# A change to a kernel

A Trainium2 kernel in raw Bass. Each change is traced through the code before it is run; then its result is given, and at the end why.

## The inputs

The reference program's inputs, by name, type and shape:

~~~text
r_dense_features: float32 [512, 128]
ids: int32 [512, 26]
tbl_0: float32 [1000, 128]
tbl_1: float32 [12500, 128]
tbl_2: float32 [1250, 128]
tbl_3: float32 [1000, 128]
tbl_4: float32 [1000, 128]
tbl_5: float32 [1000, 128]
tbl_6: float32 [125000, 128]
tbl_7: float32 [1000, 128]
tbl_8: float32 [1250, 128]
tbl_9: float32 [12500, 128]
tbl_10: float32 [1250, 128]
tbl_11: float32 [1000, 128]
tbl_12: float32 [12500, 128]
tbl_13: float32 [12500, 128]
tbl_14: float32 [12500, 128]
tbl_15: float32 [1000, 128]
tbl_16: float32 [12500, 128]
tbl_17: float32 [1000, 128]
tbl_18: float32 [1000, 128]
tbl_19: float32 [1000, 128]
tbl_20: float32 [12500, 128]
tbl_21: float32 [1000, 128]
tbl_22: float32 [1250, 128]
tbl_23: float32 [1250, 128]
tbl_24: float32 [1250, 128]
tbl_25: float32 [1250, 128]
W_top1: float32 [607, 512]
b_top1: float32 [512]
W_top2: float32 [512, 256]
b_top2: float32 [256]
W_top3: float32 [256, 1]
~~~

## The kernel

This version passes the check below.

~~~python
import itertools
from contextlib import ExitStack
import concourse.bass as bass
from concourse import mybir
BATCH = 512
FEATURES = 26
DIM = 128
TILE = 128
TILES = BATCH // TILE
HIDDEN1 = 512
HIDDEN2 = 256
SLOT_PITCH = 32
ONEHOT_TABLES = [0, 3, 4, 5, 7, 11, 15, 17, 18, 19, 21]
ONEHOT_ROWS = 1000
ROW_CHUNKS = 8
ROW_PARTS = ONEHOT_ROWS // ROW_CHUNKS
ROW_PIECES = [(0, 112), (112, ROW_PARTS)]
TABLE_BUFFERS = 3
ID_ROWS = 32
IDS_AHEAD = 2
SLOTS = FEATURES + 1
GATHERED_TABLES = [f for f in range(FEATURES) if f not in ONEHOT_TABLES]
N_ONEHOT = len(ONEHOT_TABLES)
N_GATHERED = len(GATHERED_TABLES)
DENSE_SLOT = N_ONEHOT
FIRST_GATHERED_SLOT = N_ONEHOT + 1
SLOT_FEATURE = ONEHOT_TABLES + [FEATURES] + GATHERED_TABLES
PAIR_CHUNKS = 4
BIAS_ROW = SLOTS
FULL_COPIES = [(0, 0, 4, 1), (1, 0, 23, 1), (2, 0, 8, 1), (3, 0, 0, 1)]
PAIR_COPIES = [(q, c, a, step, PAIR_CHUNKS, SLOTS if q == 0 else SLOT_PITCH) for q, c, a, step in FULL_COPIES]
PAIR_COPIES += [(1, 0, 8, 1, 4, 12), (2, 0, 19, 3, 1, 23), (0, 0, 16, 1, 3, 18), (2, 1, 20, 1, 3, 22)]
PAIR_COPIES += [(3, 0, 12, 1, 4, 16), (2, 0, 3, 1, 4, 8), (0, 0, 0, 2, 2, 3)]
def dlrm_tower(nc, gather_ids, onehot_ids, spread, tables, dense_t, w_pairs, w_dense, small, w2, identity,
               out):
    F32, I32 = mybir.dt.float32, mybir.dt.int32
    F16, F32R = mybir.dt.float16, mybir.dt.float32r
    ALU, ACT = mybir.AluOpType, mybir.ActivationFunctionType
    BATCH_T = 4
    BATCHES = -(-N_GATHERED // BATCH_T)
    BATCH_SIZE = [min(BATCH_T, N_GATHERED - BATCH_T * b) for b in range(BATCHES)]
    QUARTER = TILE // 4
    GATHERS_AHEAD, GATHERS_PER_TABLE = 5, 3
    LATER_GATHERS = GATHERS_AHEAD + GATHERS_PER_TABLE * (N_ONEHOT + 1)
    HELD_BY_DOTS, HELD_BY_BATCH, HELD_BY_LAYER1 = {42: 1, 51: 2}, {46: 10, 48: 11, 53: 12}, {55: 1, 57: 2}
    WARMING = 22
    WARMING_BETWEEN = 6
    CHUNKS1 = HIDDEN1 // 128
    CHUNKS2 = HIDDEN2 // 128
    ctx = ExitStack()
    with ctx:
        def sb(name, shape, dt=F32):
            return ctx.enter_context(nc.sbuf_tensor(name, shape, dt))
        def pb(name, shape):
            return ctx.enter_context(nc.psum_tensor(name, shape, F32))
        def sem(name):
            return ctx.enter_context(nc.semaphore(name))
        gather_idx = sb("gather_idx", [128, TILES, N_GATHERED], I32)
        rows = sb("rows", [128, 2, N_GATHERED, DIM])
        embT = sb("embT", [128, BATCH, SLOT_PITCH])
        pairs = sb("pairs", [128, 2, PAIR_CHUNKS, TILE])
        ident = sb("ident", [128, 128])
        ids_i = sb("ids_i", [ID_ROWS, BATCH], I32)
        ids_f = sb("ids_f", [128, BATCH], F16)
        spread_f = sb("spread_f", [128, N_ONEHOT * ROW_PARTS], F16)
        ids_h = sb("ids_h", [ROW_PARTS, N_ONEHOT, BATCH], F16)
        warmed = sb("warmed", [128, 128], F16)
        zeros = sb("zeros", [128, 128], F16)
        table = sb("table", [ROW_PARTS, TABLE_BUFFERS, ROW_CHUNKS, DIM])
        high = sb("high", [ROW_PARTS, 2, ROW_CHUNKS, DIM], F32R)
        low = sb("low", [ROW_PARTS, 2, ROW_CHUNKS, DIM], F32R)
        onehot = sb("onehot", [ROW_PARTS, 2, ROW_CHUNKS, BATCH], F32R)
        denseT = sb("denseT", [128, BATCH])
        wp = sb("wp", [128, PAIR_CHUNKS, HIDDEN1])
        wd = sb("wd", [128, 2, HIDDEN1])
        w2s = sb("w2s", [128, CHUNKS1, HIDDEN2])
        smalls = sb("smalls", [128, 2 * CHUNKS2])
        b2s, w3s = smalls[:, 0:CHUNKS2], smalls[:, CHUNKS2:2 * CHUNKS2]
        h1 = sb("h1", [128, 2, CHUNKS1, TILE])
        h2 = sb("h2", [128, 2, CHUNKS2, TILE])
        y = sb("y", [1, BATCH])
        turned = pb("turned", [128, BATCH_T, TILE])
        dots = pb("dots", [128, QUARTER, 2 * SLOT_PITCH])
        hidden = [pb(f"hidden{i}", [128, CHUNKS1, TILE]) for i in range(2)]
        last_layers = pb("last_layers", [128, 512])
        HALF_BATCH = BATCH // 2
        banks = [dots[:, 8 * i:8 * (i + 1), :].rearrange("p a b -> p (a b)") for i in range(4)]
        selected, relative = banks[0:2], banks[2:4]
        late = {N_ONEHOT - 2: last_layers[:, 0:HALF_BATCH],
                N_ONEHOT - 1: hidden[1][:, 0:2, :].rearrange("p a b -> p (a b)")}
        def hidden_block(t, m):
            if t == TILES - 1 and m >= CHUNKS1 // 2:
                return turned[:, m, :]
            return hidden[t % 2][:, m, :]
        gather_ids_loaded = sem("gather_ids_loaded")
        ident_loaded = sem("ident_loaded")
        spread_loaded = sem("spread_loaded")
        onehot_ids_loaded = sem("onehot_ids_loaded")
        first_loaded = [sem(f"first_loaded{i}") for i in range(2)]
        table_loaded = [sem(f"table_loaded{i}") for i in range(TABLE_BUFFERS)]
        mlp_loaded = sem("mlp_loaded")
        dense_loaded = sem("dense_loaded")
        gathered = [[sem(f"gathered{i}_{b}") for b in range(BATCHES)] for i in range(2)]
        zeros_ready = sem("zeros_ready")
        ids_padded = sem("ids_padded")
        spread_padded = sem("spread_padded")
        ids_converted = sem("ids_converted")
        ids_spread = sem("ids_spread")
        ids_relative = sem("ids_relative")
        high_ready = sem("high_ready")
        low_ready = sem("low_ready")
        onehot_ready = sem("onehot_ready")
        table_selected = sem("table_selected")
        table_placed = sem("table_placed")
        dense_placed = sem("dense_placed")
        weights_added = sem("weights_added")
        transposed = sem("transposed")
        batch_placed = [sem("batch_placed_act"), sem("batch_placed_dve")]
        pairs_filled = sem("pairs_filled")
        pads_zeroed = sem("pads_zeroed")
        dots_done = sem("dots_done")
        pairs_copied = [sem("pairs_copied_act"), sem("pairs_copied_dve")]
        layer1_done = sem("layer1_done")
        h1_ready = sem("h1_ready")
        layer2_done = sem("layer2_done")
        h2_ready = [sem("h2_ready_act"), sem("h2_ready_dve")]
        layer3_done = sem("layer3_done")
        y_ready = sem("y_ready")
        stored = sem("stored")
        HALF = ROW_CHUNKS // 2
        def parts(i):
            return [(0, HALF), (HALF, ROW_CHUNKS)] if i == 0 else [(0, ROW_CHUNKS)]
        def highs_to(i, chunk):
            return sum(len(parts(n)) for n in range(i)) + sum(first <= chunk for first, _ in parts(i))
        def lows_to(i, chunk):
            return 2 * i + 1 + chunk // HALF
        def loads_of(i):
            return i // TABLE_BUFFERS + (i % TABLE_BUFFERS > 0)
        NAMES = {"T": "table", "D": "dots", "C": "copies", "B": "batch", "P": "dense", "L": "layer1", "R": "relu1",
                 "M": "layer2", "Y": "layer3", "W": "warming"}
        STEPS = [(NAMES[w[0]], *map(int, w[1:].split("."))) for w in """
            T0 T1 B0.0 T2 B0.1 T3 B0.2 T4 B0.3 T5 B1.0 T6 T7 B1.1 T8 B1.2 T9.0 B1.3 T9.1 T9.2
            T10.0 B2.0 T9.3 T9.4 D0 C0.0 T10.1 T10.2 T10.3 T10.4 C0.1 P0 B2.1 P1 W14 B2.2
            D1 C1.0 B2.3 L0.0 L0.1 R0 C1.1 B3.0 M0 Y0
            D2 C2.0 B3.1 L1.0 L1.1 R1 C2.1 P2 B3.2 M1 B3.3 Y1
            D3 C3.0 L2.0 L2.1 R2 C3.1 P3 M2
            L3.0 Y2 L3.1 R3 M3 Y3""".split()]
        PLACERS = [0, 0, 0, 0, 0, 0, 0, 0, 1, 0, 1, 0, 1, 0, 1, 1]
        APART = 2 * BATCHES + 2
        def batch_no(t, b):
            return t * BATCHES + b
        def batch_placer(n):
            return PLACERS[n]
        def placed_by(engine, n):
            return sum(batch_placer(b) == engine for b in range(n))
        MLP_LOADS = [(smalls[:, :], small), (wd[:, :, :], w_dense), (w2s[:, :, :], w2)]
        MLP_LOADS += [(wp[:, c:last, :], w_pairs[:, c:last, :]) for c, last in ((0, 2), (2, PAIR_CHUNKS))]
        MLP_LOADED = 16 * len(MLP_LOADS)
        block = ctx.enter_context(nc.Block())
        @block.sync
        def _(sp):
            def load_rows(i, first, last, done):
                rows_of_part = tables[ONEHOT_TABLES[i]][:, :].rearrange("(p c) d -> p c d", c=ROW_CHUNKS)
                for a, b in ROW_PIECES:
                    sp.dma_start(table[a:b, i % TABLE_BUFFERS, first:last, :], rows_of_part[a:b, first:last, :]
                                 ).then_inc(done, 16)
            def load_table(i):
                if i >= TABLE_BUFFERS:
                    sp.wait_ge(low_ready, lows_to(i - TABLE_BUFFERS, ROW_CHUNKS - 1))
                load_rows(i, 0, ROW_CHUNKS, table_loaded[i % TABLE_BUFFERS])
            def load_weights(n):
                dst, src = MLP_LOADS[n]
                sp.dma_start(dst, src).then_inc(mlp_loaded, 16)
            sp.dma_start(spread_f[0:ID_ROWS, :], spread).then_inc(spread_loaded, 16)
            for n, (first, last) in enumerate(parts(0)):
                load_rows(0, first, last, first_loaded[n])
            load_table(1)
            load_table(2)
            sp.dma_start(ident[:, :], identity).then_inc(ident_loaded, 16)
            load_table(3)
            load_table(4)
            sp.dma_start(denseT[:, :], dense_t).then_inc(dense_loaded, 16)
            load_table(5)
            for n in range(len(MLP_LOADS)):
                load_table(6 + n)
                load_weights(n)
            sp.wait_ge(y_ready, TILES)
            sp.dma_start(out, y[0:1, :]).then_inc(stored, 16)
            sp.wait_ge(stored, 16)
        @block.gpsimd
        def _(pool):
            for start, end in ((ID_ROWS, 64), (64, 128)):
                nc.gpsimd.memset(spread_f[start:end, :], 0.0).then_inc(spread_padded, 1)
            pool.wait_ge(gather_ids_loaded, 16)
            for t in range(TILES):
                for n in range(N_GATHERED):
                    b = n // BATCH_T
                    k = t * N_GATHERED + n
                    if GATHERS_AHEAD + GATHERS_PER_TABLE <= k < LATER_GATHERS:
                        pool.wait_ge(table_selected, (k - GATHERS_AHEAD) // GATHERS_PER_TABLE)
                    if k in HELD_BY_DOTS:
                        pool.wait_ge(dots_done, HELD_BY_DOTS[k])
                    if k in HELD_BY_BATCH:
                        pool.wait_ge(transposed, HELD_BY_BATCH[k])
                    if k in HELD_BY_LAYER1:
                        pool.wait_ge(layer1_done, HELD_BY_LAYER1[k])
                    if t >= 2 and n % BATCH_T == 0:
                        pool.wait_ge(transposed, batch_no(t - 2, b) + 1)
                    pool.indirect_dma_start(
                        out=rows[:, t % 2, n, :], out_offset=None, in_=tables[GATHERED_TABLES[n]][:, :],
                        in_offset=bass.IndirectOffsetOnAxis(ap=gather_idx[:, t, n:n + 1], axis=0),
                    ).then_inc(gathered[t % 2][b], 16)
        def transposes_of(n):
            return last_layers[:, :].rearrange("p (a b) -> p a b", a=BATCH_T) if n == APART else turned
        def place_batch(eng, copy, engine, t, b):
            eng.wait_ge(transposed, batch_no(t, b) + 1)
            n, s = BATCH_SIZE[b], FIRST_GATHERED_SLOT + BATCH_T * b
            copy(embT[:, t * TILE:(t + 1) * TILE, s:s + n].rearrange("p b s -> p s b"),
                 transposes_of(batch_no(t, b))[:, 0:n, :]).then_inc(batch_placed[engine], 1)
        COPIES = [[(j, copy) for j in quarters for copy in PAIR_COPIES[0:4]] +
                  [(j, copy) for copy in PAIR_COPIES[4:] for j in quarters] for quarters in ((0, 1), (2, 3))]
        ALL = 2 * len(PAIR_COPIES)
        def copy_dots(eng, copy, engine, t, i):
            if i == 0:
                eng.wait_ge(dots_done, t + 1)
                if t == 0:
                    eng.wait_ge(pairs_filled, 1)
                if t >= 2:
                    eng.wait_ge(layer1_done, 2 * (t - 1))
            for n in range(ALL * i // 2, ALL * (i + 1) // 2):
                j, (q, c, column, step, columns, height) = COPIES[engine][n]
                first = SLOTS * (j % 2) + column
                source = dots[32 * j:32 * j + height, :, first:first + step * (columns - 1) + 1:step]
                under = [k for k in range(n) if COPIES[engine][k][0] == j and COPIES[engine][k][1][0] == q]
                if under:
                    eng.wait_ge(pairs_copied[engine], ALL * t + under[-1] + 1)
                copy(pairs[32 * q:32 * q + height, t % 2, c:c + columns, QUARTER * j:QUARTER * (j + 1)],
                     source.rearrange("p g c -> p c g")).then_inc(pairs_copied[engine], 1)
        @block.scalar
        def _(act):
            def copy(dst, src):
                return nc.scalar.copy(dst, src)
            def relate_ids(i):
                act.wait_ge(ids_spread, i + 1)
                nc.scalar.copy(ids_h[:, i, :], relative[i % 2][0:ROW_PARTS, :]).then_inc(ids_relative, 1)
            def split_high(i):
                for n, (first, last) in enumerate(parts(i)):
                    if i == 0:
                        act.wait_ge(first_loaded[n], 16 * len(ROW_PIECES))
                    else:
                        act.wait_ge(table_loaded[i % TABLE_BUFFERS], 16 * len(ROW_PIECES) * loads_of(i))
                    if i >= 2:
                        act.wait_ge(table_selected, i - 1)
                    nc.scalar.copy(high[:, i % 2, first:last, :], table[:, i % TABLE_BUFFERS, first:last, :]
                                   ).then_inc(high_ready, 1)
            def step(kind, t, i=0):
                if kind == "table" and i == 0:
                    if t + IDS_AHEAD < N_ONEHOT:
                        relate_ids(t + IDS_AHEAD)
                    if t + 2 < N_ONEHOT:
                        split_high(t + 2)
                    act.wait_ge(table_selected, t + 1)
                    samples = slice(0, HALF_BATCH if t in late else BATCH)
                    nc.scalar.copy(embT[:, samples, t], selected[t % 2][:, samples]).then_inc(table_placed, 1)
                elif kind == "table" and i == 4:
                    act.wait_ge(table_selected, t + 1 + len(late))
                    nc.scalar.copy(embT[:, HALF_BATCH:BATCH, t], late[t]).then_inc(table_placed, 1)
                elif kind == "batch" and batch_placer(batch_no(t, i)) == 0:
                    place_batch(act, copy, 0, t, i)
                elif kind == "copies":
                    copy_dots(act, copy, 0, t, i)
                elif kind == "relu1":
                    for n in range(2):
                        act.wait_ge(layer1_done, 2 * (t + 1) if t < TILES - 1 else 2 * t + 1 + n)
                        blocks = slice(CHUNKS1 // 2 * n, CHUNKS1 // 2 * (n + 1))
                        bank = turned if t == TILES - 1 and n == 1 else hidden[t % 2]
                        nc.scalar.activation(h1[:, t % 2, blocks, :], bank[:, blocks, :], ACT.Relu
                                             ).then_inc(h1_ready, 1)
                elif kind == "layer2":
                    act.wait_ge(layer2_done, CHUNKS2 * t + 1)
                    nc.scalar.activation(h2[:, t % 2, 0, :], last_layers[:, 0:TILE], ACT.Relu,
                                         bias=b2s[:, 0:1]).then_inc(h2_ready[0], 1)
            act.dma_start(ids_i[:, :], onehot_ids).then_inc(onehot_ids_loaded, 16)
            act.dma_start(gather_idx[:, :, :], gather_ids).then_inc(gather_ids_loaded, 16)
            act.wait_ge(zeros_ready, 1)
            nc.scalar.activation(warmed[:, :], zeros[:, :], ACT.Identity)
            act.wait_ge(onehot_ids_loaded, 16)
            nc.scalar.copy(ids_f[0:ID_ROWS, :], ids_i[:, :]).then_inc(ids_converted, 1)
            relate_ids(0)
            split_high(0)
            relate_ids(1)
            split_high(1)
            for s in STEPS:
                step(*s)
        @block.vector
        def _(dve):
            def copy(dst, src):
                return nc.vector.tensor_copy(dst, src)
            def make_onehot(i, first, last):
                if i >= 2:
                    dve.wait_ge(table_selected, i - 1)
                dve.wait_ge(ids_relative, i + 1)
                for c in range(first, last):
                    nc.vector.tensor_scalar(onehot[:, i % 2, c, :], ids_h[:, i, :], float(c),
                                            None, ALU.is_equal).then_inc(onehot_ready, 1)
            def split_low(i, n):
                first, last = HALF * n, HALF * (n + 1)
                dve.wait_ge(high_ready, highs_to(i, first))
                if i >= 2:
                    dve.wait_ge(table_selected, i - 1)
                nc.vector.tensor_tensor(low[:, i % 2, first:last, :], table[:, i % TABLE_BUFFERS, first:last, :],
                                        high[:, i % 2, first:last, :].bitcast(F32), ALU.subtract
                                        ).then_inc(low_ready, 1)
            def step(kind, t, i=0):
                if kind == "table" and i == 0:
                    if t + 1 < N_ONEHOT:
                        make_onehot(t + 1, 0, 2)
                        split_low(t + 1, 0)
                        make_onehot(t + 1, 2, HALF + 1)
                        split_low(t + 1, 1)
                        make_onehot(t + 1, HALF + 1, ROW_CHUNKS)
                    if t == 2:
                        dve.wait_ge(dense_loaded, 16)
                        nc.vector.tensor_copy(embT[:, :, DENSE_SLOT].rearrange("p (a g u) -> p a u g", u=2, g=QUARTER),
                                              denseT[:, :].rearrange("p (a u g) -> p a u g", u=2, g=QUARTER)
                                              ).then_inc(dense_placed, 1)
                    if t + 1 == N_ONEHOT:
                        dve.wait_ge(mlp_loaded, MLP_LOADED)
                        nc.vector.tensor_tensor(wd[:, 0, :], wd[:, 0, :], wd[:, 1, :], ALU.add
                                                ).then_inc(weights_added, 1)
                        nc.vector.memset(pairs[0:32, :, :, :], 1.0).then_inc(pairs_filled, 1)
                elif kind == "batch" and batch_placer(batch_no(t, i)) == 1:
                    place_batch(dve, copy, 1, t, i)
                elif kind == "copies":
                    copy_dots(dve, copy, 1, t, i)
                elif kind == "layer2":
                    dve.wait_ge(layer2_done, CHUNKS2 * (t + 1))
                    nc.vector.tensor_scalar(h2[:, t % 2, 1, :], hidden[t % 2][:, 0, :], b2s[:, 1:2], 0.0,
                                            ALU.add, ALU.max).then_inc(h2_ready[1], 1)
                elif kind == "layer3":
                    dve.wait_ge(layer3_done, t + 1)
                    nc.vector.tensor_copy(y[0:1, t * TILE:(t + 1) * TILE], last_layers[0:1, TILE:2 * TILE]
                                          ).then_inc(y_ready, 1)
            nc.vector.memset(zeros[:, :], 0.0).then_inc(zeros_ready, 1)
            for first, last in ((ID_ROWS, 64), (64, 128)):
                nc.vector.memset(ids_f[first:last, :], 0.0).then_inc(ids_padded, 1)
            nc.vector.memset(embT[:, :, SLOTS:SLOT_PITCH], 0.0).then_inc(pads_zeroed, 1)
            for n in range(2):
                make_onehot(0, HALF * n, HALF * (n + 1))
                split_low(0, n)
            for s in STEPS:
                step(*s)
        @block.tensor
        def _(pe):
            def cols(m):
                return slice(128 * m, 128 * (m + 1))
            def spread_ids(i):
                if i == 0:
                    pe.wait_ge(ids_padded, 2)
                    pe.wait_ge(spread_padded, 2)
                    pe.wait_ge(spread_loaded, 16)
                    pe.wait_ge(ids_converted, 1)
                if i >= 2:
                    pe.wait_ge(ids_relative, i - 1)
                nc.tensor.matmul(relative[i % 2][0:ROW_PARTS, :], spread_f[:, ROW_PARTS * i:ROW_PARTS * (i + 1)],
                                 ids_f[:, :], start=True, stop=True
                                 ).then_inc(ids_spread, 1)
            def warm(count):
                for _ in range(count):
                    nc.tensor.matmul(last_layers[:, 0:128], zeros[:, :], zeros[:, :], start=True, stop=True)
            def step(kind, t, i=0):
                if kind == "warming":
                    pe.wait_ge(table_placed, N_ONEHOT + 1)
                    warm(t)
                elif kind == "table" and i == 0:
                    if t + IDS_AHEAD < N_ONEHOT:
                        spread_ids(t + IDS_AHEAD)
                    if t >= 2:
                        pe.wait_ge(table_placed, t - 1)
                    samples = slice(0, HALF_BATCH if t in late else BATCH)
                    for first, after in ((0, HALF), (HALF, ROW_CHUNKS)):
                        order = [(part, c) for c in range(first, after) for part in (high, low)]
                        if t == 0:
                            order = [(part, c) for part in (high, low) for c in range(first, after)]
                        for part, c in order:
                            if c == first and part is high:
                                pe.wait_ge(high_ready, highs_to(t, c))
                            if c == first and part is low:
                                pe.wait_ge(low_ready, lows_to(t, c))
                            if part is high:
                                pe.wait_ge(onehot_ready, t * ROW_CHUNKS + c + 1)
                            last = nc.tensor.matmul(selected[t % 2][:, samples], part[:, t % 2, c, :],
                                                    onehot[:, t % 2, c, samples],
                                                    start=(part is high and c == 0),
                                                    stop=(part is low and c == ROW_CHUNKS - 1))
                    last.then_inc(table_selected, 1)
                elif kind == "table":
                    for c in (2 * i - 2, 2 * i - 1):
                        for part in (high, low):
                            last = nc.tensor.matmul(late[t], part[:, t % 2, c, :],
                                                    onehot[:, t % 2, c, HALF_BATCH:BATCH],
                                                    start=(part is high and c == 0),
                                                    stop=(part is low and c == ROW_CHUNKS - 1))
                    if i == 4:
                        last.then_inc(table_selected, 1)
                elif kind == "batch":
                    n = batch_no(t, i)
                    if n == 0:
                        pe.wait_ge(ident_loaded, 16)
                    pe.wait_ge(gathered[t % 2][i], 16 * BATCH_SIZE[i] * (t // 2 + 1))
                    if n == APART:
                        pe.wait_ge(table_placed, N_ONEHOT + 1)
                    elif n >= 1:
                        previous = n - 2 if n == APART + 1 else n - 1
                        placer = batch_placer(previous)
                        pe.wait_ge(batch_placed[placer], placed_by(placer, previous + 1))
                    for m in range(BATCH_SIZE[i]):
                        last = nc.tensor.transpose(transposes_of(n)[:, m, :], rows[:, t % 2, BATCH_T * i + m, :],
                                                   ident[:, :])
                    last.then_inc(transposed, 1)
                elif kind == "dots":
                    for engine in range(2):
                        pe.wait_ge(batch_placed[engine], placed_by(engine, batch_no(t + 1, 0)))
                    if t == 0:
                        pe.wait_ge(pads_zeroed, 1)
                        pe.wait_ge(dense_placed, 1)
                        pe.wait_ge(ids_relative, N_ONEHOT)
                        pe.wait_ge(table_placed, N_ONEHOT)
                    if t == HALF_BATCH // TILE:
                        pe.wait_ge(table_placed, N_ONEHOT + len(late))
                    if t >= 1:
                        for engine in range(2):
                            pe.wait_ge(pairs_copied[engine], ALL * t)
                    for g in range(QUARTER):
                        for h in range(2):
                            s = t * TILE + 2 * (QUARTER * h + g)
                            last = nc.tensor.matmul(dots[64 * h:64 * (h + 1), g, 0:2 * SLOTS],
                                                    embT[:, s:s + 2, :].rearrange("p u s -> p (u s)"),
                                                    embT[:, s:s + 2, 0:SLOTS], start=True, stop=True)
                    last.then_inc(dots_done, 1)
                elif kind == "dense":
                    if t == 0:
                        pe.wait_ge(mlp_loaded, MLP_LOADED)
                        pe.wait_ge(weights_added, 1)
                    if t == 1:
                        pe.wait_ge(table_placed, N_ONEHOT + len(late))
                    if t >= 2:
                        pe.wait_ge(h2_ready[1], t - 1)
                    if t == TILES - 1:
                        for engine in range(2):
                            pe.wait_ge(batch_placed[engine], placed_by(engine, batch_no(TILES, 0)))
                    for m in range(CHUNKS1):
                        nc.tensor.matmul(hidden_block(t, m), wd[:, 0, cols(m)], denseT[:, t * TILE:(t + 1) * TILE],
                                         start=(m == 0 or t == TILES - 1 and m == CHUNKS1 // 2), stop=False,
                                         skip_group_check=True)
                elif kind == "layer1":
                    if i == 0:
                        for engine in range(2):
                            pe.wait_ge(pairs_copied[engine], ALL * (t + 1))
                    for m in (2 * i, 2 * i + 1):
                        for c in range(PAIR_CHUNKS):
                            last = nc.tensor.matmul(hidden_block(t, m), wp[:, c, cols(m)], pairs[:, t % 2, c, :],
                                                    start=False, stop=(c == PAIR_CHUNKS - 1), skip_group_check=True)
                    last.then_inc(layer1_done, 1)
                elif kind == "layer2":
                    if t == 0:
                        placer = batch_placer(APART)
                        pe.wait_ge(batch_placed[placer], placed_by(placer, APART + 1))
                    else:
                        pe.wait_ge(y_ready, t)
                    half, results = CHUNKS1 // 2, (last_layers[:, 0:TILE], hidden[t % 2][:, 0, :])
                    order = [(m, c) for m in range(CHUNKS2) for c in range(CHUNKS1)]
                    if t == TILES - 1:
                        order.sort(key=lambda mc: mc[1] // half)
                    for m, c in order:
                        if m == 0 and c % half == 0:
                            pe.wait_ge(h1_ready, 2 * t + 1 + c // half)
                        last = nc.tensor.matmul(results[m], w2s[:, c, 128 * m:128 * (m + 1)],
                                                h1[:, t % 2, c, :], start=(c == 0), stop=(c == CHUNKS1 - 1))
                        if c == CHUNKS1 - 1:
                            last.then_inc(layer2_done, 1)
                elif kind == "layer3":
                    for c in range(CHUNKS2):
                        pe.wait_ge(h2_ready[c], t + 1)
                        last = nc.tensor.matmul(last_layers[0:1, TILE:2 * TILE], w3s[:, c:c + 1],
                                                h2[:, t % 2, c, :], start=(c == 0), stop=(c == CHUNKS2 - 1))
                    last.then_inc(layer3_done, 1)
            pe.wait_ge(zeros_ready, 1)
            warm(WARMING)
            for i in range(IDS_AHEAD):
                spread_ids(i)
                warm(WARMING_BETWEEN)
            for s in STEPS:
                step(*s)
def pair_row(a, b):
    a, b = min(a, b), max(a, b)
    if b == FEATURES:
        return DIM + a
    return DIM + FEATURES + a * (2 * FEATURES - a - 1) // 2 + b - a - 1
def kernel(**inputs):
    import numpy as np
    import concourse.bacc as bacc
    from concourse.bass_utils import run_bass_kernel_spmd
    ids = np.asarray(inputs["ids"])
    w1 = np.asarray(inputs["W_top1"])
    column = np.zeros((128, PAIR_CHUNKS), int)
    for q, c, a, step, columns, height in PAIR_COPIES:
        column[32 * q:32 * q + height, c:c + columns] = np.arange(a, a + step * columns, step)
    place, placed = np.full((128, PAIR_CHUNKS), w1.shape[0]), set()
    for p, c in itertools.product(range(128), range(PAIR_CHUNKS)):
        pair = frozenset((p % 32, int(column[p, c])))
        if p % 32 < SLOTS and len(pair) == 2 and pair not in placed:
            placed.add(pair)
            place[p, c] = pair_row(*(SLOT_FEATURE[k] for k in pair))
    assert len(placed) == SLOTS * (SLOTS - 1) // 2
    place[BIAS_ROW, 0] = w1.shape[0] + 1
    bias = np.asarray(inputs["b_top1"]).reshape(1, HIDDEN1)
    padded = np.concatenate([w1, np.zeros((1, HIDDEN1), w1.dtype), bias])
    spread = np.zeros((ID_ROWS, N_ONEHOT * ROW_PARTS), np.float16)
    for i in range(N_ONEHOT):
        spread[i, ROW_PARTS * i:ROW_PARTS * (i + 1)] = 1.0
        spread[N_ONEHOT, ROW_PARTS * i:ROW_PARTS * (i + 1)] = np.arange(0, -ONEHOT_ROWS, -ROW_CHUNKS)
    order = np.arange(BATCH).reshape(-1, 2, TILE // 4).transpose(0, 2, 1).reshape(-1)
    ids = ids[order]
    onehot_ids = np.zeros((ID_ROWS, BATCH), np.int32)
    onehot_ids[0:N_ONEHOT] = ids[:, ONEHOT_TABLES].T
    onehot_ids[N_ONEHOT] = 1
    arrays = {
        "gather_ids": ids[:, GATHERED_TABLES].reshape(TILES, TILE, N_GATHERED).transpose(1, 0, 2),
        "onehot_ids": onehot_ids,
        "spread": spread,
        "dense_t": np.asarray(inputs["r_dense_features"]).T,
        "w_pairs": padded[place],
        "w_dense": np.stack([w1[0:DIM], w1[w1.shape[0] - DIM:]], axis=1),
        "small": np.concatenate([np.asarray(inputs[n]).reshape(-1, 128).T for n in ("b_top2", "W_top3")], axis=1),
        "w2": np.asarray(inputs["W_top2"]).reshape(-1, 128, HIDDEN2).transpose(1, 0, 2),
        "identity": np.eye(128, dtype=np.float32),
    }
    arrays |= {f"tbl_{f}": np.asarray(inputs[f"tbl_{f}"]) for f in range(FEATURES)}
    arrays = {n: np.ascontiguousarray(a) for n, a in arrays.items()}
    nc = bacc.Bacc("TRN2", target_bir_lowering=False, num_devices=1)
    aps = {n: nc.dram_tensor(n, a.shape, mybir.dt.from_np(a.dtype), kind="ExternalInput").ap()
           for n, a in arrays.items()}
    out = nc.dram_tensor("out", (1, BATCH), mybir.dt.float32, kind="ExternalOutput").ap()
    dlrm_tower(nc, aps["gather_ids"], aps["onehot_ids"], aps["spread"], [aps[f"tbl_{f}"] for f in range(FEATURES)], aps["dense_t"], aps["w_pairs"], aps["w_dense"],
               aps["small"], aps["w2"], aps["identity"], out)
    r = run_bass_kernel_spmd(nc, [arrays], core_ids=[0])
    return r.results[0]["out"].reshape(BATCH, 1)
~~~

## The check

Each version is built for the chip and then run in the instruction-level simulator with its race detector on. The run must end, and the outputs must be finite and agree with the reference within bounds. A version can fail by a data race, a semaphore race, a deadlock, NaN or inf, wrong values, a read of memory that it has not written, or a refusal by the build. The simulator fills memory that was never written with NaN and refuses most reads of bytes that still belong to an earlier tile.

## Change 1, to the kernel above

~~~diff
--- before.py
+++ after.py
@@ -195,6 +195,10 @@
             for t in range(TILES):
                 for n in range(N_GATHERED):
                     b = n // BATCH_T
+                    if n % BATCH_T == 2:
+                        t0, b0 = divmod(batch_no(t, b) - 1, BATCHES)
+                        if t0 >= 0:
+                            pool.wait_ge(gathered[t0 % 2][b0], 16 * BATCH_SIZE[b0] * (t0 // 2 + 1))
                     k = t * N_GATHERED + n
                     if GATHERS_AHEAD + GATHERS_PER_TABLE <= k < LATER_GATHERS:
                         pool.wait_ge(table_selected, (k - GATHERS_AHEAD) // GATHERS_PER_TABLE)
~~~

### Trace

1. The diff has one hunk, in the `@block.gpsimd` gather loop. After `b = n // BATCH_T` and before `k` is computed, each `n` with `n % BATCH_T == 2` computes `t0, b0 = divmod(batch_no(t, b) - 1, BATCHES)`. If `t0 >= 0`, it issues `pool.wait_ge(gathered[t0 % 2][b0], 16 * BATCH_SIZE[b0] * (t0 // 2 + 1))`. It touches eight existing semaphores, read only. No buffer, bank, shape or increment changes.

2. Constants and names. FEATURES is 26 and there are 11 one-hot tables, so N_GATHERED = 15, BATCHES = 4 and BATCH_SIZE = [4, 4, 4, 3]. The condition holds at n = 2, 6, 10, 14, with b = 0, 1, 2, 3. `batch_no` is defined in the outer function before the block runs, and `t0` and `b0` collide with nothing the loop uses. Indices `t0 % 2` in 0..1 and `b0` in 0..3 fit the 2 by 4 list.

3. First trips. At t=0, n=2, `divmod(-1, 4)` gives (-1, 3), so the guard skips the wait. At t=0, n=6, `divmod(0, 4)` gives (0, 0), and the wait is for `gathered[0][0]` at 16*4*1 = 64. Gathers n=0..3 are already issued on that semaphore, 16 each, total 64. At n=10 the batch is (0, 1), value 64, from n=4..7. At n=14 it is (0, 2), again 64, from n=8..11.

4. Is the short last batch counted properly? At t=1, n=2, batch 4-1 = 3 gives (0, 3), wait value 16*3*1 = 48. Gathers n=12, 13, 14 of t=0 supply exactly 48. At t=2, n=2, batch 7 gives (1, 3): `gathered[1][3]` at 48, supplied by t=1. At t=3, n=2, batch 11 gives (2, 3): `gathered[0][3]` at 96, which is 48 from t=0 plus 48 from t=2. The counts agree.

5. Last trip: t=3, n=14, batch 15-1 = 14 gives (3, 2). The value is 16*4*2 = 128 on `gathered[1][2]`: 64 from t=1 and 64 from t=3, n=8..11, all issued before n=14. No later gather touches it.

6. Can the new waits close a cycle? Every increment awaited comes from an indirect DMA that this same queue has already issued. Its index list was loaded before `pool.wait_ge(gather_ids_loaded, 16)` passed, and its destination was released by waits that passed before issue. The Trainium skill's page "DMA: Bandwidth & Descriptors" states that DMA engines do not wait on semaphores, so an issued gather finishes without help from PE. Pool therefore always gets past each new wait.

7. Do the neighbouring waits gain a dependency? At k=47 (t=3, n=2), the new wait is on batch 11, whose gathers are k=42..44, issued earlier. The one before it, k=46, waits for `transposed` 10, meaning batches 0..9, whose gathers end at k=37. At k=53 the value 12 needs batches 0..11, ending at k=44. At k=57 `layer1_done` 2 needs tile 0 only. PE reaches these steps using gathers already issued, and the new waits hold none of those back permanently.

8. Could different increments satisfy one wait? The same DMA page warns that several DMAs sharing a semaphore can fill a partial count with early engine completions. Here each threshold is the full sum of every increment issued so far on that semaphore, 16 per gather, so nothing else can substitute. The next increments to `gathered[t0 % 2][b0]` come at t0+2, after this wait in Pool program order. No semaphore is cleared.

9. PE's wait `16 * BATCH_SIZE[i] * (t // 2 + 1)` uses the same totals. Reuse of `rows` still stands behind `pool.wait_ge(transposed, batch_no(t - 2, b) + 1)` at n % 4 == 0, which is untouched. The new lines only delay later gathers; the ordering of `rows` reads and writes keeps every former edge.

10. Legality: a `wait_ge` on the gpsimd queue against a DMA semaphore is the same form as `pool.wait_ge(gather_ids_loaded, 16)`. Fifteen waits are added (16 sites less one skipped), and no semaphore is allocated.

11. Weighing: no fault was met. The riskiest addition is the wait at t=1, n=2 on the three-gather batch. Its factor `BATCH_SIZE[b0]`, giving 48, closes it, since a factor taken for four gathers would have asked for 64. The forecast is a correct run, with fewer gathers in flight at a time.

Verdict before the run: it passes the check (chance of passing: 96 in 100).

### Result

The version passed the check. It also gave the right result on a Trainium2 chip.

## Why change 1 passed

A near version failed with a semaphore race:

~~~text
SemaphoreRace: Pool (I-111) waits for semaphore $111 gathered0_0 >= 16, which can be met by Pool (I-102) (incremented it to 16) and also by Pool (I-108) (incremented it to 48): on hardware the wait may pass after either.
~~~

From that version to this one:

~~~diff
--- before.py
+++ after.py
@@ -41,5 +41,4 @@
     BATCH_SIZE = [min(BATCH_T, N_GATHERED - BATCH_T * b) for b in range(BATCHES)]
     QUARTER = TILE // 4
-    IN_FLIGHT = 3
     GATHERS_AHEAD, GATHERS_PER_TABLE = 5, 3
     LATER_GATHERS = GATHERS_AHEAD + GATHERS_PER_TABLE * (N_ONEHOT + 1)
@@ -197,8 +196,8 @@
                 for n in range(N_GATHERED):
                     b = n // BATCH_T
-                    if t * N_GATHERED + n >= IN_FLIGHT:
-                        t0, n0 = divmod(t * N_GATHERED + n - IN_FLIGHT, N_GATHERED)
-                        pool.wait_ge(gathered[t0 % 2][n0 // BATCH_T], 16 * (BATCH_SIZE[n0 // BATCH_T] * (t0 // 2)
-                                                                           + n0 % BATCH_T + 1))
+                    if n % BATCH_T == 2:
+                        t0, b0 = divmod(batch_no(t, b) - 1, BATCHES)
+                        if t0 >= 0:
+                            pool.wait_ge(gathered[t0 % 2][b0], 16 * BATCH_SIZE[b0] * (t0 // 2 + 1))
                     k = t * N_GATHERED + n
                     if GATHERS_AHEAD + GATHERS_PER_TABLE <= k < LATER_GATHERS:
~~~

The change could most easily break in the value of its new wait, because all gathers of a batch share one semaphore. The value is `16 * BATCH_SIZE[b0] * (t0 // 2 + 1)`, the sum of every increment issued on that semaphore by then. At t=0, n=6 that is 64, after the gathers n=0..3. At t=1, n=2 it is 48, from three gathers. At t=3, n=14 it is 128. A full total is met only when every gather on the semaphore has landed, and the next use of the semaphore comes after the wait in Pool's order.

The near version waited per gather. With `IN_FLIGHT = 3`, the gather n=3 of t=0 was preceded by a wait for `n0 % BATCH_T + 1` = 1 gather, value 16, while three were issued and could bring the semaphore to 48. The message says so: `gathered0_0 >= 16` can be met by I-102 (to 16) or I-108 (to 48). I-102 and I-108 are likely the first and third gathers. The rule comes from the message, and the Trainium skill's DMA page agrees: increments of DMAs in flight on one semaphore can fill a partial count. The waits cannot hang, since each awaits gathers Pool has already issued.

The trace in hindsight. The forecast was right. Step 8 decided it: each threshold is the full sum issued so far, and steps 3 to 5 supply the numbers 64, 48 and 128. Step 6 closes the deadlock doubt.

Step 7 is false where it says "`layer1_done` 2 needs tile 0 only". PE runs `D1` and `B2.3` before `L0.0 L0.1` in `STEPS`, so that value also needs gathers through batch 11, up to k=44. Those are issued before k=57, so the conclusion stands. The pass settles the doubts about a cycle and about the short batch's 48. No step rested on left-out lines.

To carry over. When a wait is added on a semaphore shared by several gathers in flight, check that its value equals the sum of all increments issued on it by that point, short batch included, or that each increment left out is ordered after those counted. For a wait on a compute engine's progress, follow that engine's program order to find every gather it needs.
